# A change to a kernel

A Trainium2 kernel in Tile for eight cores. Each change is traced through the code before it is run; then its result is given, and at the end why.

## The inputs

From the reference program:

~~~python
kernel_name = 'mk_seq_postln_d1_jaxref_r8_bc137d'
~~~

The reference program's inputs, by name, type and shape, before any split over the cores:

~~~text
L0_attn_x: bfloat16 [4, 1024, 128]
L0_attn_W_in: bfloat16 [384, 128]
L0_attn_W_out: bfloat16 [128, 192]
L0_attn_conv_w: bfloat16 [192, 1, 3]
L0_attn_conv_b: bfloat16 [192]
L0_attn_dt_w: bfloat16 [192, 192]
L0_attn_dt_b: bfloat16 [192]
L0_attn_A: bfloat16 [192]
L0_attn_Dp: bfloat16 [192]
L0_ffn_gate_w: bfloat16 [8, 128]
L0_ffn_w1: bfloat16 [8, 128, 128]
L0_ffn_b1: bfloat16 [8, 128]
L0_ffn_w2: bfloat16 [8, 128, 128]
L0_ffn_b2: bfloat16 [8, 128]
L0_ffn_w3: bfloat16 [8, 128, 128]
L0_ffn_b3: bfloat16 [8, 128]
L0_ffn_sw1: bfloat16 [128, 128]
L0_ffn_sb1: bfloat16 [128]
L0_ffn_sw2: bfloat16 [128, 128]
L0_ffn_sb2: bfloat16 [128]
L0_ffn_sw3: bfloat16 [128, 128]
L0_ffn_sb3: bfloat16 [128]
~~~

## The kernel

This version passes the check below.

~~~python
import concourse.tile as tile
from concourse import mybir, bass
from concourse.libnrt import PhysicalAddress, get_fabric, logical_to_physical_core_id
BF = mybir.dt.bfloat16
F32 = mybir.dt.float32
ET = mybir.EngineType
OP = mybir.AluOpType
AF = mybir.ActivationFunctionType
AX = mybir.AxisListType
NARM = 128
def input_shard_spec():
    return {}
def _pa(arm, r):
    base = arm.logical - arm.logical % 8
    return PhysicalAddress.from_phys(
        logical_to_physical_core_id(base + r, arm.node_id_4), node_id=arm.node_id_4
    )
def _mask(a, b):
    return get_fabric().get_dma_mask(a.rid, int(a.se_id), b.rid, int(b.se_id))
def _first(m, n):
    return sum(1 << i for i in [i for i in range(16) if m >> i & 1][:n])
def kernel(tc, ins, outs):
    nc = tc.nc
    out = outs[0]
    I = {k.replace("L0_attn_", "").replace("L0_ffn_", ""): v for k, v in ins.items()}
    xf = I["x"][:, :, :].rearrange("b l d -> (b l) d")
    of = out[:, :, :].rearrange("b l d -> (b l) d")
    act = nc.scalar.activation
    mm = nc.tensor.matmul
    V = nc.vector
    G = nc.gpsimd
    def vec192(ap):
        return ap[:].rearrange("(j p) -> p j", p=96)
    with tc.tile_pool(name="sb", bufs=1) as sb, tc.tile_pool(name="wk", bufs=4) as wk, \
            tc.psum_pool(name="ps", bufs=1) as ps, \
            tc.manual_schedule(engines={ET.PE, ET.Activation, ET.DVE, ET.Pool, ET.SP}):
        nth = [0]
        def psum(tag, dt=F32, cols=512):
            if tag == "h3":
                nth[0] += 1
                tag = "h3" + "abc"[nth[0] % 3]
            return ps.tile([128, cols], dt, name="ps_" + tag, tag=tag, bufs=2 if tag in ("h1", "y") else 1)
        def T(shape, name, dt=BF):
            return sb.tile(shape, dt, name=name)
        xin = T([128, 2, 2, 128], "xin")
        xh = T([2, 128], "xh")
        allo = T([128, 8, 4, 128], "allo")
        car = T([96, 2, 2], "car", F32)
        carr = T([96, 2, 2], "carr", F32)
        cars = T([96, 2], "cars", F32)
        win = T([96, 4, 128], "win")
        cwb = T([128, 192, 3], "cwb")
        dtw = T([96, 2, 192], "dtw")
        wo = T([128, 192], "wo")
        vecs = T([96, 4, 2], "vecs")
        vf = T([96, 4, 2], "vf", F32)
        bcol = T([128, 2, 9], "bcol")
        ge = T([8, 128], "ge")
        gec = T([8, 128], "gec")
        gw = T([128, 8], "gw")
        b2 = T([128, 128], "b2")
        w1 = T([128, 9, 128], "w1")
        w3 = T([128, 9, 128], "w3")
        w2r = T([128, 9, 128], "w2r")
        w2 = T([128, 9, 128], "w2")
        w2m = T([128, 9], "w2m", F32)
        b2r = T([128, 128], "b2r")
        b2m = T([128, 1], "b2m", F32)
        ident = T([128, 128], "ident")
        cen = T([128, 128], "cen")
        zz = T([128, 512], "zz")
        ct = T([128, 512], "ct")
        eps = T([128, 1], "eps", F32)
        def dummies(n, dep=None):
            p = psum("cb")
            for _ in range(n):
                mm(p[:], lhsT=zz[:, 0:128] if dep is None else dep, rhs=zz[:], start=True, stop=True)
        V.memset(xh[:], 0.0)
        G.dma_start(out=cwb[:], in_=I["conv_w"][:, :, :].rearrange("(a e) o k -> a (e o) k", a=1).to_broadcast([128, 192, 3]))
        for arm in tc.SwitchCoreId([ET.SP], n=NARM):
            r = arm.logical % 8
            nc.sync.dma_start(out=xin[:], in_=xf[r * 512:(r + 1) * 512, :].rearrange("(h p s) d -> p h s d", h=2, s=2))
            row = (r + 1) * 512 if r % 2 == 0 else r * 512 - 1
            dst = 1 if r % 2 == 0 else 0
            nc.sync.dma_start(out=xh[dst:dst + 1, :], in_=xf[row:row + 1, :])
        winr = I["W_in"][:, :].rearrange("(j p) d -> p j d", p=96)
        nc.scalar.preload_act_table(AF.Silu)
        nc.scalar.dma_start(out=win[:, 2:4, :], in_=winr[:, 2:4, :])
        nc.scalar.dma_start(out=win[:, 0:2, :], in_=winr[:, 0:2, :])
        V.memset(zz[:], 0.0)
        V.memset(ident[:], 1.0)
        dummies(4)
        G.affine_select(out=ident[:], in_=ident[:], compare_op=OP.is_equal, fill=0.0, base=0,
                        pattern=[[-1, 128]], channel_multiplier=1)
        for i, nm in enumerate(["conv_b", "dt_b", "A", "Dp"]):
            G.dma_start(out=vecs[:, i, :], in_=vec192(I[nm]))
        conv_b, dt_b = vecs[:, 0, :], vecs[:, 1, :]
        Aw, Dp = vf[:, 2, :], vf[:, 3, :]
        nc.sync.dma_start(out=dtw[:], in_=I["dt_w"][:, :].rearrange("(j p) c -> p j c", p=96))
        nc.sync.dma_start(out=wo[:], in_=I["W_out"][:, :])
        nc.sync.dma_start(out=ge[:], in_=I["gate_w"][:, :])
        V.memset(carr[:], 0.0)
        V.memset(eps[:], 1e-5)
        V.memset(b2r[:], 0.0)
        V.memset(ct[:], 1.0)
        wT = T([128, 4, 192], "wT")
        xT = T([128, 514], "xT")
        px = [psum(tag, BF, 1024) for tag in ("h3", "y")]
        for t in range(4):
            nc.tensor.transpose(px[t // 2][:, t % 2 * 128:(t % 2 + 1) * 128], xin[:, t // 2, t % 2, :], ident[:])
        pz = psum("h1", BF, 1024)
        for i in range(2, 4):
            nc.tensor.transpose(pz[:, (i - 2) * 96:(i - 1) * 96], win[:, i, :], ident[:96, :96])
        dummies(1)
        pw = psum("h3", BF, 1024)
        for i in range(2):
            nc.tensor.transpose(pw[:, i * 96:(i + 1) * 96], win[:, i, :], ident[:96, :96])
        nc.tensor.transpose(pw[:, 192:194], xh[:], ident[:2, :2])
        for h, copy in ((0, nc.scalar.copy), (1, nc.vector.tensor_copy)):
            copy(xT[:, 1 + 256 * h:257 + 256 * h].rearrange("d (p s) -> d s p", s=2),
                 px[h][:, 0:256].rearrange("d (s p) -> d s p", s=2))
        V.tensor_copy(out=wT[:, 3, :], in_=pz[:, 0:192])
        for k in (1, 0, 2):
            V.tensor_tensor(out=wT[:, k, :], in0=pw[:, 0:192], in1=cwb[:, :, k], op=OP.mult)
            if k == 1:
                for i in range(2):
                    V.tensor_copy(out=xT[:, 513 * i:513 * i + 1], in_=pw[:, 192 + i:193 + i])
        V.tensor_scalar(out=cen[:], in0=ident[:], scalar1=-1.0 / 128, scalar2=None, op0=OP.add)
        xc = T([96, 2, 512], "xc")
        sz = T([96, 2, 512], "sz")
        dt = T([96, 2, 512], "dt")
        ae = T([96, 2, 512], "ae")
        u = T([96, 2, 512], "u")
        w = T([96, 2, 512], "w")
        cs = T([96, 2, 512], "cs")
        q = T([96, 2, 512], "q")
        y1 = T([96, 2, 512], "y1")
        pp = T([96, 2, 512], "pp")
        dwT = T([96, 2, 192], "dwT")
        woT = T([96, 2, 136], "woT")
        woD = T([96, 2, 136], "woD")
        woC = T([96, 2, 136], "woC")
        for j in range(2):
            p = psum("h3")
            mm(p[:96, :], lhsT=wT[:, 3, j * 96:(j + 1) * 96], rhs=xT[:, 1:513], start=True, stop=True)
            act(sz[:, j, :], p[:96, :], AF.Silu)
        for j in range(2):
            p = psum("h1")
            for k in (1, 0, 2):
                mm(p[:96, :], lhsT=wT[:, k, j * 96:(j + 1) * 96], rhs=xT[:, k:k + 512], start=(k == 1), stop=(k == 2))
            act(xc[:, j, :], p[:96, :], AF.Silu, bias=conv_b[:, j:j + 1])
        pd = psum("cb", BF, 1024)
        for cj in range(2):
            for ej in range(2):
                nc.tensor.transpose(pd[:96, cj * 192 + ej * 96:cj * 192 + (ej + 1) * 96],
                                    dtw[:, ej, cj * 96:(cj + 1) * 96], ident[:96, :96])
        po = psum("y")
        for cj in range(2):
            mm(po[:96, cj * 128:(cj + 1) * 128], lhsT=wo[:, cj * 96:(cj + 1) * 96], rhs=cen[:], start=True, stop=True)
        V.tensor_copy(out=dwT[:], in_=pd[:96, 0:384])
        V.tensor_copy(out=woT[:, :, 0:128], in_=po[:96, 0:256].rearrange("p (j d) -> p j d", j=2))
        V.tensor_copy(out=vf[:], in_=vecs[:])
        gst, gmv = T([8, 6], "gst", F32), T([8, 2], "gmv", F32)
        V.bn_stats(out=gst[:], in_=ge[:])
        V.bn_aggr(out=gmv[:], in_=gst[:])
        V.tensor_scalar(out=gec[:], in0=ge[:], scalar1=gmv[:, 0:1], scalar2=None, op0=OP.subtract)
        for j in range(2):
            p = psum("h1")
            for c in range(2):
                mm(p[:96, :], lhsT=dwT[:, c, j * 96:(j + 1) * 96], rhs=xc[:, c, :], start=(c == 0), stop=(c == 1))
            act(dt[:, j, :], p[:96, :], AF.Softplus, bias=dt_b[:, j:j + 1])
        nc.scalar.preload_act_table_set("natural_log_exp_and_others")
        pg = psum("y", BF, 1024)
        nc.tensor.transpose(pg[:, 0:8], gec[:], ident[:8, :8])
        V.tensor_copy(out=gw[:], in_=pg[:, 0:8])
        pg = psum("h3")
        for j in range(2):
            mm(pg[:96, j * 8:(j + 1) * 8], lhsT=wo[:, j * 96:(j + 1) * 96], rhs=gw[:], start=True, stop=True)
        V.tensor_copy(out=woT[:, :, 128:136], in_=pg[:96, 0:16].rearrange("p (j e) -> p j e", j=2))
        for t, nm in ((w2r, "w2"), (w1, "w1"), (w3, "w3")):
            nc.sync.dma_start(out=t[:, 8, :], in_=I["s" + nm][:, :])
            nc.sync.dma_start(out=t[:, 0:8, :], in_=I[nm][:, :, :].rearrange("e d f -> d e f"))
            if t is w2r:
                G.dma_start(out=b2r[0:8, :], in_=I["b2"][:, :])
                G.dma_start(out=b2r[8:9, :], in_=I["sb2"][:].rearrange("(o f) -> o f", o=1))
        for i, (a, s) in enumerate([("b1", "sb1"), ("b3", "sb3")]):
            G.dma_start(out=bcol[:, i, 0:8], in_=I[a][:, :].rearrange("e f -> f e"))
            G.dma_start(out=bcol[:, i, 8:9], in_=I[s][:].rearrange("(f o) -> f o", o=1))
        cc_cm = tc.collective(replica_groups=[list(range(8))], shared_outs=[carr[:], allo[:]], sems=5)
        cc = cc_cm.__enter__()
        rs = cc.sems[0]
        H = [slice(0, 256), slice(256, 512)]
        for j in range(2):
            G.tensor_tensor(out=pp[:, j, :], in0=xc[:, j, :], in1=sz[:, j, :], op=OP.mult)
            V.tensor_scalar(out=woD[:, j, :], in0=woT[:, j, :], scalar1=Dp[:, j:j + 1], scalar2=None, op0=OP.mult)
        vs = [psum(tag)[:, 0:128] for tag in ("y", "h3", "y", "h3")]
        lg = [psum("h1"), psum("h3")]
        def vo(t):
            return vs[t]
        def lgt(t):
            return lg[t // 2][:, t % 2 * 8:(t % 2 + 1) * 8]
        def out_proj(t, ch, wgt, stop=False):
            for j in range(2):
                mm(vo(t), lhsT=ch[:, j, tok(t)], rhs=wgt[:, j, 0:128], start=False, stop=stop and j == 1)
            for j in range(2):
                mm(lgt(t), lhsT=ch[:, j, tok(t)], rhs=wgt[:, j, 128:136], start=False, stop=stop and j == 1 and t % 2 == 1)
        def tok(t, lo=0):
            return slice(lo + 256 * (t // 2) + t % 2, lo + 256 * (t // 2) + 256, 2)
        for t in range(4):
            mm(vo(t), lhsT=xT[:, tok(t, 1)], rhs=cen[:], start=True, stop=False)
            mm(lgt(t), lhsT=xT[:, tok(t, 1)], rhs=gw[:], start=(t % 2 == 0), stop=False)
        dummies(13)
        for t in range(4):
            out_proj(t, pp, woD)
        dummies(3)
        for j in range(2):
            act(ae[:, j, :], dt[:, j, :], AF.Exp, scale=Aw[:, j:j + 1])
            V.tensor_tensor(out=u[:, j, :], in0=xc[:, j, :], in1=dt[:, j, :], op=OP.mult)
        V.reduce_sum(out=w2m[:], in_=w2r[:], axis=AX.X)
        V.tensor_scalar(out=w2m[:], in0=w2m[:], scalar1=-1.0 / 128, scalar2=None, op0=OP.mult)
        def center(e):
            act(w2[:, e, :], w2r[:, e, :], AF.Identity, bias=w2m[:, e:e + 1])
        for e in range(5):
            center(e)
        for j in range(2):
            for h in range(2):
                V.scalar_tensor_tensor(out=w[:, j, H[h]], in0=u[:, j, H[h]], scalar=1.0, in1=ae[:, j, H[h]],
                                       op0=OP.mult, op1=OP.mult, accum_out=car[:, h, j:j + 1])
            G.tensor_tensor(out=q[:, j, H[0]], in0=ae[:, j, H[0]], in1=sz[:, j, H[0]], op=OP.mult)
        for arm in tc.SwitchCoreId([ET.Pool], n=NARM):
            r = arm.logical % 8
            if r % 2 == 0:
                pa = _pa(arm, r ^ 1)
                cc.remote_dma(carr[:], car[:], remote_sem=rs, pid=pa.pnc, routing_id=pa.rid,
                              dma_engine_mask=_first(_mask(arm.pa, pa), 1))
        for arm in tc.SwitchCoreId([ET.Pool], n=NARM):
            if arm.logical % 2:
                cc.wait_inc(rs, 1, acquire=[carr[:]])
        G.tensor_tensor(out=cars[:], in0=carr[:, 0, :], in1=carr[:, 1, :], op=OP.add)
        for j in range(2):
            G.tensor_tensor(out=q[:, j, H[1]], in0=ae[:, j, H[1]], in1=sz[:, j, H[1]], op=OP.mult)
        for j in range(2):
            act(woC[:, j, :], woT[:, j, :], AF.Copy, scale=cars[:, j:j + 1])
        for e in range(5, 9):
            G.tensor_scalar(out=w2[:, e, :], in0=w2r[:, e, :], scalar1=w2m[:, e:e + 1], scalar2=None, op0=OP.add)
        def scan(j, h):
            V.tensor_tensor_scan(out=cs[:, j, H[h]], data0=w[:, j, H[h]], data1=w[:, j, H[h]],
                                 initial=0.0 if h == 0 else car[:, 0, j:j + 1], op0=OP.add, op1=OP.bypass)
        def y1h(h):
            V.tensor_tensor(out=y1[:, :, H[h]], in0=cs[:, :, H[h]], in1=q[:, :, H[h]], op=OP.mult)
            for t in (2 * h, 2 * h + 1):
                out_proj(t, y1, woT, True)
        def carried(h):
            for t in (2 * h, 2 * h + 1):
                out_proj(t, q, woC)
        class LN:
            def __init__(self, src, dst, nm, rstd=None):
                self.src, self.dst = [p[:, 0:128] for p in src], dst
                self.st = T([128, 2, 6], nm + "st", F32)
                self.mv = T([128, 2, 2], nm + "mv", F32)
                self.lv = T([128, 2], nm + "lv", F32)
                self.rstd = T([128, 2], nm + "rs", F32) if rstd is None else rstd
            def stats(self, on_act=(1,)):
                for t in range(2):
                    if t in on_act:
                        act(junk[:], self.src[t], AF.Square, scale=128 ** -0.5, accum_out=self.mv[:, t, 1:2])
                    else:
                        V.bn_stats(out=self.st[:, t, :], in_=self.src[t])
                        V.bn_aggr(out=self.mv[:, t, :], in_=self.st[:, t, :])
            def scales(self):
                act(self.lv[:], self.mv[:, :, 1], AF.Ln, bias=eps[:])
                act(self.rstd[:], self.lv[:], AF.Exp, scale=-0.5)
            def norm2(self, on_act=(1,)):
                for t in range(2):
                    if t in on_act:
                        act(self.dst[:, t, :], self.src[t], AF.Copy, scale=self.rstd[:, t:t + 1])
                    else:
                        V.tensor_scalar(out=self.dst[:, t, :], in0=self.src[t], scalar1=self.rstd[:, t:t + 1], scalar2=None,
                                        op0=OP.mult)
        junk = T([128, 128], "junk")
        x1 = T([128, 4, 128], "x1")
        rs4 = T([128, 4], "rs4", F32)
        x1T = T([128, 512], "x1T")
        L1 = [LN(vs[2 * h:2 * h + 2], x1[:, 2 * h:2 * h + 2], "a%d" % h, rs4[:, 2 * h:2 * h + 2]) for h in range(2)]
        def x1t(h):
            pt = psum("h1", BF, 1024)
            for t in range(2):
                nc.tensor.transpose(pt[:, t * 128:(t + 1) * 128], x1[:, 2 * h + t, :], ident[:])
            return pt
        yo = T([128, 4, 128], "yo")
        def send():
            for arm in tc.SwitchCoreId([ET.Pool], n=NARM):
                r = arm.logical % 8
                pa = _pa(arm, 0)
                def m(s):
                    k = _mask(_pa(arm, s), pa)
                    return k
                for h in range(2):
                    sl = slice(2 * h, 2 * h + 2)
                    if r != 0:
                        cc.remote_dma(allo[:, r, sl], yo[:, sl], remote_sem=cc.sems[1 + 2 * h + (r > 3)],
                                      pid=pa.pnc, routing_id=pa.rid, dma_engine_mask=m(r))
                    else:
                        for i, (lo, hi) in enumerate(((1, 4), (4, 8))):
                            cc.wait_inc(cc.sems[1 + 2 * h + i], sum(bin(m(s)).count("1") for s in range(lo, hi)),
                                        acquire=[allo[:, lo:hi, sl]])
        ofr = of[:, :].rearrange("(r h p s) d -> p r h s d", p=128, h=2, s=2)
        def store():
            for arm in tc.SwitchCoreId([ET.SP], n=NARM):
                if arm.logical % 8 == 0:
                    own = of[0:512, :].rearrange("(h p s) d -> p h s d", h=2, s=2)
                    yor = yo[:].rearrange("p (h s) d -> p h s d", h=2)
                    for h in range(2):
                        nc.sync.dma_start(out=own[:, h], in_=yor[:, h])
                        for lo, hi in ((1, 4), (4, 8)):
                            nc.sync.dma_start(out=ofr[:, lo:hi, h], in_=allo[:, lo:hi, 2 * h:2 * h + 2])
        bc = [128, 2, 8]
        mx, dl, ex, mk, cf = (T([128, 4, 8], nm, F32) for nm in ("mx", "dl", "ex", "mk", "cf"))
        sm, rsm = T([128, 4], "sm", F32), T([128, 4], "rsm", F32)
        c16 = T([128, 4, 8], "c16")
        def top(h):
            rr = lg[h][:, 0:16].rearrange("p (t e) -> p t e", e=8)
            hs = slice(2 * h, 2 * h + 2)
            for t in range(2):
                V.max(out=mx[:, 2 * h + t, :], in_=rr[:, t, :])
            V.tensor_tensor(out=dl[:, hs], in0=rr, in1=mx[:, hs, 0:1].to_broadcast(bc), op=OP.subtract)
        def top2(h):
            rr = lg[h][:, 0:16].rearrange("p (t e) -> p t e", e=8)
            hs = slice(2 * h, 2 * h + 2)
            V.tensor_tensor(out=mk[:, hs], in0=rr, in1=mx[:, hs, 1:2].to_broadcast(bc), op=OP.is_ge)
        scan(0, 0)
        scan(1, 0)
        carried(0)
        y1h(0)
        L1[0].stats((0, 1))
        L1[0].scales()
        carried(1)
        dummies(4)
        scan(0, 1)
        scan(1, 1)
        L1[0].norm2((0, 1))
        y1h(1)
        pt = x1t(0)
        top(0)
        top2(0)
        L1[1].stats()
        V.tensor_copy(out=x1T[:, H[0]], in_=pt[:, 0:256])
        L1[1].scales()
        top(1)
        dummies(1)
        H3ACT = (7,)
        P, S, g, cbs = {}, {}, {}, {}
        def p1(e, sl=slice(0, 512), tag="h1"):
            P.setdefault(e, [None, None])
            if P[e][0] is None:
                P[e][0] = psum(tag)
            mm(P[e][0][:, sl], lhsT=w1[:, e, :], rhs=x1T[:, sl], start=True, stop=True)
        def p3(e, sl=slice(0, 512)):
            P.setdefault(e, [None, None])
            if P[e][1] is None:
                P[e][1] = psum("h3")
            mm(P[e][1][:, sl], lhsT=w3[:, e, :], rhs=x1T[:, sl], start=True, stop=True)
        p1(0, H[0], "y")
        p3(0, H[0])
        p1(1, H[0])
        V.tensor_tensor(out=dl[:], in0=dl[:], in1=rs4[:].unsqueeze(2).to_broadcast([128, 4, 8]), op=OP.mult)
        L1[1].norm2()
        act(ex[:], dl[:], AF.Exp)
        nc.scalar.preload_act_table(AF.Silu)
        dummies(1)
        pt = x1t(1)
        p3(1, H[0])
        p3(2, H[0])
        top2(1)
        V.reduce_sum(out=sm[:], in_=ex[:], axis=AX.X)
        V.tensor_tensor(out=cf[:], in0=ex[:], in1=mk[:], op=OP.mult)
        V.reciprocal(out=rsm[:], in_=sm[:])
        V.tensor_tensor(out=c16[:], in0=cf[:], in1=rsm[:].unsqueeze(2).to_broadcast([128, 4, 8]), op=OP.mult)
        V.tensor_copy(out=x1T[:, H[1]], in_=pt[:, 0:256])
        V.reduce_sum(out=b2m[:], in_=b2r[:], axis=AX.X)
        G.tensor_scalar(out=b2m[:], in0=b2m[:], scalar1=-1.0 / 128, scalar2=None, op0=OP.mult)
        G.tensor_scalar(out=b2[:], in0=b2r[:], scalar1=b2m[:], scalar2=None, op0=OP.add)
        ys = []
        def yt(t):
            return ys[t]
        def residual(t, tag):
            ys.append(psum(tag)[:, 0:128])
            mm(yt(t), lhsT=x1T[:, t * 128:(t + 1) * 128], rhs=ident[:], start=True, stop=False)
        def bias2(t):
            mm(yt(t), lhsT=ct[:, t * 128:(t + 1) * 128], rhs=b2[:], start=False, stop=False)
        def issue_silu(e):
            S[e] = wk.tile([128, 512], BF, name="s1", tag="s1")
            act(S[e][:], P[e][0][:], AF.Silu, bias=bcol[:, 0, e:e + 1])
        def h3_act(e):
            h3 = wk.tile([128, 512], BF, name="h3e", tag="h3e")
            act(h3[:], P[e][1][:], AF.Identity, bias=bcol[:, 1, e:e + 1])
            P[e] = [P[e][0], h3, P[e][1]]
        def glu(e, sl=slice(0, 512)):
            if e not in g:
                g[e] = wk.tile([128, 512], BF, name="g", tag="g", bufs=9)
            if e in H3ACT:
                V.tensor_tensor(out=g[e][:, sl], in0=P[e][1][:, sl], in1=S[e][:, sl], op=OP.mult)
            else:
                V.scalar_tensor_tensor(out=g[e][:, sl], in0=P[e][1][:, sl], scalar=bcol[:, 1, e:e + 1], in1=S[e][:, sl],
                                       op0=OP.add, op1=OP.mult)
        gc = {}
        def scale(e, eng, sl=slice(0, 512)):
            if e not in gc:
                gc[e] = wk.tile([128, 512], BF, name="gc", tag="gc", bufs=8)
            eng.tensor_tensor(out=gc[e][:, sl], in0=g[e][:, sl], in1=cbs[e][:, sl], op=OP.mult)
        def down(e, tiles=range(4), stop=False):
            for t in tiles:
                mm(yt(t), lhsT=gc.get(e, g[e])[:, t * 128:(t + 1) * 128], rhs=w2[:, e, :], start=False, stop=stop)
        half = [slice(0, 256), slice(256, 512)]
        pc = psum("cb", BF, 1024)
        cbd = T([128, 6, 512], "cbd")
        def bcast(e, dst):
            for t in range(4):
                nc.tensor.transpose(dst[:, t * 128:(t + 1) * 128], c16[:, t, e:e + 1].to_broadcast([128, 128]), ident[:])
        bk = psum("y", BF, 1024)
        bcast(0, bk)
        V.tensor_copy(out=cbd[:, 0, :], in_=bk[:, 0:512])
        p1(0, H[1])
        issue_silu(0)
        for t in range(4):
            nc.tensor.transpose(pc[:8, t * 128:(t + 1) * 128], c16[:, t, :], ident[:])
        V.tensor_copy(out=ct[0:8, :], in_=pc[:8, 0:512])
        for e in (1, 2, 3, 5, 4):
            nc.sync.dma_start(out=cbd[:, e, :], in_=ct[e:e + 1, :].unsqueeze(1).to_broadcast([1, 128, 512]))
        for e in range(6):
            cbs[e] = cbd[:, e, :]
        p1(1, H[1])
        issue_silu(1)
        p3(0, H[1])
        glu(0)
        scale(0, G)
        p1(2)
        issue_silu(2)
        p3(1, H[1])
        bk = psum("cb", BF, 1024)
        for e in (6, 7):
            cbs[e] = bk[:, (e - 6) * 512:(e - 5) * 512]
        bcast(6, cbs[6])
        residual(0, "y")
        bias2(0)
        glu(1)
        scale(1, G)
        p1(3)
        issue_silu(3)
        p3(2, H[1])
        bcast(7, cbs[7])
        glu(2)
        p1(4)
        issue_silu(4)
        p3(3)
        glu(3)
        p1(5)
        issue_silu(5)
        p3(4)
        glu(4)
        residual(1, "y")
        bias2(1)
        for h in range(2):
            for e in (2, 3, 4):
                scale(e, G, half[h])
        p1(6)
        issue_silu(6)
        p3(5)
        glu(5)
        p1(7)
        issue_silu(7)
        p3(6)
        glu(6)
        p1(8)
        issue_silu(8)
        p3(7)
        h3_act(7)
        down(0, (0, 1))
        p3(8)
        down(1, (0, 1))
        nc.scalar.preload_act_table_set("natural_log_exp_and_others")
        for t in (2, 3):
            residual(t, "h1")
            bias2(t)
        down(0, (2, 3))
        down(1, (2, 3))
        A, B = (0, 1), (2, 3)
        scale(5, V, half[0])
        scale(6, V, half[0])
        glu(8, half[0])
        glu(7, half[0])
        scale(5, V, half[1])
        scale(7, V, half[0])
        scale(6, V, half[1])
        down(2, A)
        down(5, A)
        down(3, A)
        down(6, A)
        for t in A:
            down(4, (t,))
            down(8, (t,))
            down(7, (t,), True)
        L2 = [LN([yt(2 * h), yt(2 * h + 1)], yo[:, 2 * h:2 * h + 2], "b%d" % h) for h in range(2)]
        L2[0].stats()
        L2[0].scales()
        glu(7, half[1])
        down(2, B)
        down(5, B)
        down(6, B)
        down(3, B)
        down(4, B)
        glu(8, half[1])
        scale(7, V, half[1])
        for t in B:
            down(8, (t,))
            down(7, (t,), True)
        L2[0].norm2()
        L2[1].stats()
        L2[1].scales()
        L2[1].norm2()
        send()
        store()
        cc_cm.__exit__(None, None, None)
~~~

## The check

Each version is built for the chip and then run in the instruction-level simulator with its race detector on. The run must end, and the outputs must be finite and agree with the reference within bounds. A version can fail by a data race, a semaphore race, a deadlock, NaN or inf, wrong values, a read of memory that it has not written, or a refusal by the build. The simulator fills memory that was never written with NaN and refuses most reads of bytes that still belong to an earlier tile. Tile gives a tile its slot at its first write; tiles of one tag take their slots in the order in which the code first writes them, while other ready work may be reordered; a deadlock over slots is found when the kernel is built.

## Change 1, to the kernel above

~~~diff
--- before.py
+++ after.py
@@ -29,8 +29,6 @@
     mm = nc.tensor.matmul
     V = nc.vector
     G = nc.gpsimd
-    def vec192(ap):
-        return ap[:].rearrange("(j p) -> p j", p=96)
     with tc.tile_pool(name="sb", bufs=1) as sb, tc.tile_pool(name="wk", bufs=4) as wk, \
             tc.psum_pool(name="ps", bufs=1) as ps, \
             tc.manual_schedule(engines={ET.PE, ET.Activation, ET.DVE, ET.Pool, ET.SP}):
@@ -45,15 +43,17 @@
         xin = T([128, 2, 2, 128], "xin")
         xh = T([2, 128], "xh")
         allo = T([128, 8, 4, 128], "allo")
-        car = T([96, 2, 2], "car", F32)
-        carr = T([96, 2, 2], "carr", F32)
-        cars = T([96, 2], "cars", F32)
+        car = T([128, 3], "car", F32)
+        carr = T([128, 3], "carr", F32)
+        cars = T([128, 2], "cars", F32)
+        fold = T([128, 128], "fold", F32)
+        shift = T([128, 128], "shift", F32)
         win = T([96, 4, 128], "win")
         cwb = T([128, 192, 3], "cwb")
         dtw = T([96, 2, 192], "dtw")
         wo = T([128, 192], "wo")
-        vecs = T([96, 4, 2], "vecs")
-        vf = T([96, 4, 2], "vf", F32)
+        vr = T([4, 192], "vr")
+        vf = T([128, 2, 4], "vf", F32)
         bcol = T([128, 2, 9], "bcol")
         ge = T([8, 128], "ge")
         gec = T([8, 128], "gec")
@@ -93,9 +93,8 @@
         G.affine_select(out=ident[:], in_=ident[:], compare_op=OP.is_equal, fill=0.0, base=0,
                         pattern=[[-1, 128]], channel_multiplier=1)
         for i, nm in enumerate(["conv_b", "dt_b", "A", "Dp"]):
-            G.dma_start(out=vecs[:, i, :], in_=vec192(I[nm]))
-        conv_b, dt_b = vecs[:, 0, :], vecs[:, 1, :]
-        Aw, Dp = vf[:, 2, :], vf[:, 3, :]
+            G.dma_start(out=vr[i:i + 1, :], in_=I[nm][:].rearrange("(o c) -> o c", o=1))
+        conv_b, dt_b, Aw, Dp = (vf[:, :, i] for i in range(4))
         nc.sync.dma_start(out=dtw[:], in_=I["dt_w"][:, :].rearrange("(j p) c -> p j c", p=96))
         nc.sync.dma_start(out=wo[:], in_=I["W_out"][:, :])
         nc.sync.dma_start(out=ge[:], in_=I["gate_w"][:, :])
@@ -126,57 +125,73 @@
                 for i in range(2):
                     V.tensor_copy(out=xT[:, 513 * i:513 * i + 1], in_=pw[:, 192 + i:193 + i])
         V.tensor_scalar(out=cen[:], in0=ident[:], scalar1=-1.0 / 128, scalar2=None, op0=OP.add)
-        xc = T([96, 2, 512], "xc")
-        sz = T([96, 2, 512], "sz")
-        dt = T([96, 2, 512], "dt")
-        ae = T([96, 2, 512], "ae")
-        u = T([96, 2, 512], "u")
-        w = T([96, 2, 512], "w")
-        cs = T([96, 2, 512], "cs")
-        q = T([96, 2, 512], "q")
-        y1 = T([96, 2, 512], "y1")
-        pp = T([96, 2, 512], "pp")
-        dwT = T([96, 2, 192], "dwT")
-        woT = T([96, 2, 136], "woT")
-        woD = T([96, 2, 136], "woD")
-        woC = T([96, 2, 136], "woC")
+        xc, sz, dt, ae, u, w, cs, q, y1, pp = (T([128, 768], nm) for nm in ("xc", "sz", "dt", "ae", "u", "w", "cs", "q", "y1", "pp"))
+        dwT = T([128, 2, 192], "dwT")
+        woT = T([128, 2, 136], "woT")
+        woD = T([128, 2, 136], "woD")
+        woC = T([128, 2, 136], "woC")
+        COL = [slice(0, 512), slice(512, 768)]
+        LOW = [slice(0, 64), slice(64, 128)]
+        def proj(p, j, ks):
+            for k in ks:
+                st = dict(start=(k == ks[0]), stop=(k == ks[-1]))
+                lo = min(k, 2) if k < 3 else 1
+                if j == 0:
+                    mm(p[:], lhsT=wT[:, k, 0:128], rhs=xT[:, lo:lo + 512], **st)
+                else:
+                    for h in range(2):
+                        mm(p[LOW[h], 0:256], lhsT=wT[:, k, 128:192], rhs=xT[:, lo + 256 * h:lo + 256 * h + 256], **st)
         for j in range(2):
             p = psum("h3")
-            mm(p[:96, :], lhsT=wT[:, 3, j * 96:(j + 1) * 96], rhs=xT[:, 1:513], start=True, stop=True)
-            act(sz[:, j, :], p[:96, :], AF.Silu)
+            proj(p, j, (3,))
+            act(sz[:, COL[j]], p[:, 0:512 - 256 * j], AF.Silu)
+        pv = psum("cb", BF, 1024)
+        nc.tensor.transpose(pv[:, 0:4], vr[:, 0:128], ident[:4, :4])
+        for h in range(2):
+            nc.tensor.transpose(pv[LOW[h], 4:8], vr[:, 128:192], ident[:4, :4])
+        V.tensor_copy(out=vf[:], in_=pv[:, 0:8].rearrange("p (j i) -> p j i", i=4))
         for j in range(2):
             p = psum("h1")
-            for k in (1, 0, 2):
-                mm(p[:96, :], lhsT=wT[:, k, j * 96:(j + 1) * 96], rhs=xT[:, k:k + 512], start=(k == 1), stop=(k == 2))
-            act(xc[:, j, :], p[:96, :], AF.Silu, bias=conv_b[:, j:j + 1])
+            proj(p, j, (1, 0, 2))
+            act(xc[:, COL[j]], p[:, 0:512 - 256 * j], AF.Silu, bias=conv_b[:, j:j + 1])
         pd = psum("cb", BF, 1024)
-        for cj in range(2):
-            for ej in range(2):
-                nc.tensor.transpose(pd[:96, cj * 192 + ej * 96:cj * 192 + (ej + 1) * 96],
-                                    dtw[:, ej, cj * 96:(cj + 1) * 96], ident[:96, :96])
+        for ej in range(2):
+            nc.tensor.transpose(pd[:, ej * 96:(ej + 1) * 96], dtw[:, ej, 0:128], ident[:96, :96])
+            for h in range(2):
+                nc.tensor.transpose(pd[LOW[h], 192 + ej * 96:192 + (ej + 1) * 96], dtw[:, ej, 128:192], ident[:96, :96])
+        def wo_times(p, rhs, n):
+            mm(p[:, 0:n], lhsT=wo[:, 0:128], rhs=rhs, start=True, stop=True)
+            for h in range(2):
+                mm(p[LOW[h], n:2 * n], lhsT=wo[:, 128:192], rhs=rhs, start=True, stop=True)
         po = psum("y")
-        for cj in range(2):
-            mm(po[:96, cj * 128:(cj + 1) * 128], lhsT=wo[:, cj * 96:(cj + 1) * 96], rhs=cen[:], start=True, stop=True)
-        V.tensor_copy(out=dwT[:], in_=pd[:96, 0:384])
-        V.tensor_copy(out=woT[:, :, 0:128], in_=po[:96, 0:256].rearrange("p (j d) -> p j d", j=2))
-        V.tensor_copy(out=vf[:], in_=vecs[:])
+        wo_times(po, cen[:], 128)
+        V.tensor_copy(out=dwT[:], in_=pd[:, 0:384].rearrange("p (j e) -> p j e", j=2))
+        V.tensor_copy(out=woT[:, :, 0:128], in_=po[:, 0:256].rearrange("p (j d) -> p j d", j=2))
+        for i in range(2):
+            G.tensor_tensor(out=fold[:, LOW[i]], in0=ident[:, 0:64], in1=ident[:, 64:128], op=OP.add)
+        G.memset(shift[:, 0:64], 0.0)
+        G.tensor_copy(out=shift[:, 64:128], in_=ident[:, 0:64])
         gst, gmv = T([8, 6], "gst", F32), T([8, 2], "gmv", F32)
         V.bn_stats(out=gst[:], in_=ge[:])
         V.bn_aggr(out=gmv[:], in_=gst[:])
         V.tensor_scalar(out=gec[:], in0=ge[:], scalar1=gmv[:, 0:1], scalar2=None, op0=OP.subtract)
-        for j in range(2):
-            p = psum("h1")
-            for c in range(2):
-                mm(p[:96, :], lhsT=dwT[:, c, j * 96:(j + 1) * 96], rhs=xc[:, c, :], start=(c == 0), stop=(c == 1))
-            act(dt[:, j, :], p[:96, :], AF.Softplus, bias=dt_b[:, j:j + 1])
+        p = psum("h1")
+        mm(p[:], lhsT=dwT[:, 0, 0:128], rhs=xc[:, 0:512], start=True, stop=False)
+        for h in range(2):
+            mm(p[:, 256 * h:256 * h + 256], lhsT=dwT[LOW[h], 1, 0:128], rhs=xc[LOW[h], 512:768], start=False, stop=h == 1)
+        act(dt[:, COL[0]], p[:], AF.Softplus, bias=dt_b[:, 0:1])
+        p = psum("h1")
+        for h in range(2):
+            mm(p[LOW[h], 0:256], lhsT=dwT[:, 0, 128:192], rhs=xc[:, 256 * h:256 * h + 256], start=True, stop=False)
+            mm(p[LOW[h], 0:256], lhsT=dwT[LOW[h], 1, 128:192], rhs=xc[LOW[h], 512:768], start=False, stop=True)
+        act(dt[:, COL[1]], p[:, 0:256], AF.Softplus, bias=dt_b[:, 1:2])
         nc.scalar.preload_act_table_set("natural_log_exp_and_others")
         pg = psum("y", BF, 1024)
         nc.tensor.transpose(pg[:, 0:8], gec[:], ident[:8, :8])
         V.tensor_copy(out=gw[:], in_=pg[:, 0:8])
         pg = psum("h3")
-        for j in range(2):
-            mm(pg[:96, j * 8:(j + 1) * 8], lhsT=wo[:, j * 96:(j + 1) * 96], rhs=gw[:], start=True, stop=True)
-        V.tensor_copy(out=woT[:, :, 128:136], in_=pg[:96, 0:16].rearrange("p (j e) -> p j e", j=2))
+        wo_times(pg, gw[:], 8)
+        V.tensor_copy(out=woT[:, :, 128:136], in_=pg[:, 0:16].rearrange("p (j e) -> p j e", j=2))
         for t, nm in ((w2r, "w2"), (w1, "w1"), (w3, "w3")):
             nc.sync.dma_start(out=t[:, 8, :], in_=I["s" + nm][:, :])
             nc.sync.dma_start(out=t[:, 0:8, :], in_=I[nm][:, :, :].rearrange("e d f -> d e f"))
@@ -191,7 +206,7 @@
         rs = cc.sems[0]
         H = [slice(0, 256), slice(256, 512)]
         for j in range(2):
-            G.tensor_tensor(out=pp[:, j, :], in0=xc[:, j, :], in1=sz[:, j, :], op=OP.mult)
+            G.tensor_tensor(out=pp[:, COL[j]], in0=xc[:, COL[j]], in1=sz[:, COL[j]], op=OP.mult)
             V.tensor_scalar(out=woD[:, j, :], in0=woT[:, j, :], scalar1=Dp[:, j:j + 1], scalar2=None, op0=OP.mult)
         vs = [psum(tag)[:, 0:128] for tag in ("y", "h3", "y", "h3")]
         lg = [psum("h1"), psum("h3")]
@@ -199,11 +214,13 @@
             return vs[t]
         def lgt(t):
             return lg[t // 2][:, t % 2 * 8:(t % 2 + 1) * 8]
-        def out_proj(t, ch, wgt, stop=False):
-            for j in range(2):
-                mm(vo(t), lhsT=ch[:, j, tok(t)], rhs=wgt[:, j, 0:128], start=False, stop=stop and j == 1)
-            for j in range(2):
-                mm(lgt(t), lhsT=ch[:, j, tok(t)], rhs=wgt[:, j, 128:136], start=False, stop=stop and j == 1 and t % 2 == 1)
+        def out_proj(t, ch, wgt, stop=False, js=(0, 1)):
+            h, o = t // 2, t % 2
+            lw = [(ch[:, tok(t)], wgt[:, 0]), (ch[LOW[h], 512 + o:768:2], wgt[LOW[h], 1])]
+            for j in js:
+                mm(vo(t), lhsT=lw[j][0], rhs=lw[j][1][:, 0:128], start=False, stop=stop and j == js[-1])
+            for j in js:
+                mm(lgt(t), lhsT=lw[j][0], rhs=lw[j][1][:, 128:136], start=False, stop=stop and j == js[-1] and t % 2 == 1)
         def tok(t, lo=0):
             return slice(lo + 256 * (t // 2) + t % 2, lo + 256 * (t // 2) + 256, 2)
         for t in range(4):
@@ -214,19 +231,20 @@
             out_proj(t, pp, woD)
         dummies(3)
         for j in range(2):
-            act(ae[:, j, :], dt[:, j, :], AF.Exp, scale=Aw[:, j:j + 1])
-            V.tensor_tensor(out=u[:, j, :], in0=xc[:, j, :], in1=dt[:, j, :], op=OP.mult)
+            act(ae[:, COL[j]], dt[:, COL[j]], AF.Exp, scale=Aw[:, j:j + 1])
+            V.tensor_tensor(out=u[:, COL[j]], in0=xc[:, COL[j]], in1=dt[:, COL[j]], op=OP.mult)
         V.reduce_sum(out=w2m[:], in_=w2r[:], axis=AX.X)
         V.tensor_scalar(out=w2m[:], in0=w2m[:], scalar1=-1.0 / 128, scalar2=None, op0=OP.mult)
         def center(e):
             act(w2[:, e, :], w2r[:, e, :], AF.Identity, bias=w2m[:, e:e + 1])
         for e in range(5):
             center(e)
-        for j in range(2):
-            for h in range(2):
-                V.scalar_tensor_tensor(out=w[:, j, H[h]], in0=u[:, j, H[h]], scalar=1.0, in1=ae[:, j, H[h]],
-                                       op0=OP.mult, op1=OP.mult, accum_out=car[:, h, j:j + 1])
-            G.tensor_tensor(out=q[:, j, H[0]], in0=ae[:, j, H[0]], in1=sz[:, j, H[0]], op=OP.mult)
+        H = [slice(0, 256), slice(256, 512), slice(512, 768)]
+        for i in (0, 1, 2):
+            V.scalar_tensor_tensor(out=w[:, H[i]], in0=u[:, H[i]], scalar=1.0, in1=ae[:, H[i]],
+                                   op0=OP.mult, op1=OP.mult, accum_out=car[:, i:i + 1])
+        for i in (0, 2):
+            G.tensor_tensor(out=q[:, H[i]], in0=ae[:, H[i]], in1=sz[:, H[i]], op=OP.mult)
         for arm in tc.SwitchCoreId([ET.Pool], n=NARM):
             r = arm.logical % 8
             if r % 2 == 0:
@@ -236,20 +254,19 @@
         for arm in tc.SwitchCoreId([ET.Pool], n=NARM):
             if arm.logical % 2:
                 cc.wait_inc(rs, 1, acquire=[carr[:]])
-        G.tensor_tensor(out=cars[:], in0=carr[:, 0, :], in1=carr[:, 1, :], op=OP.add)
-        for j in range(2):
-            G.tensor_tensor(out=q[:, j, H[1]], in0=ae[:, j, H[1]], in1=sz[:, j, H[1]], op=OP.mult)
-        for j in range(2):
-            act(woC[:, j, :], woT[:, j, :], AF.Copy, scale=cars[:, j:j + 1])
+        G.tensor_tensor(out=cars[:, 0:1], in0=carr[:, 0:1], in1=carr[:, 1:2], op=OP.add)
+        pcar = psum("cb")
+        mm(pcar[:, 0:1], lhsT=shift[:], rhs=car[:, 2:3], start=True, stop=False)
+        mm(pcar[:, 0:1], lhsT=fold[:], rhs=carr[:, 2:3], start=False, stop=True)
+        G.tensor_tensor(out=q[:, H[1]], in0=ae[:, H[1]], in1=sz[:, H[1]], op=OP.mult)
+        act(woC[:, 0, :], woT[:, 0, :], AF.Copy, scale=cars[:, 0:1])
+        nc.scalar.copy(cars[:, 1:2], pcar[:, 0:1])
+        act(woC[:, 1, :], woT[:, 1, :], AF.Copy, scale=cars[:, 1:2])
         for e in range(5, 9):
             G.tensor_scalar(out=w2[:, e, :], in0=w2r[:, e, :], scalar1=w2m[:, e:e + 1], scalar2=None, op0=OP.add)
-        def scan(j, h):
-            V.tensor_tensor_scan(out=cs[:, j, H[h]], data0=w[:, j, H[h]], data1=w[:, j, H[h]],
-                                 initial=0.0 if h == 0 else car[:, 0, j:j + 1], op0=OP.add, op1=OP.bypass)
-        def y1h(h):
-            V.tensor_tensor(out=y1[:, :, H[h]], in0=cs[:, :, H[h]], in1=q[:, :, H[h]], op=OP.mult)
-            for t in (2 * h, 2 * h + 1):
-                out_proj(t, y1, woT, True)
+        def scan(i):
+            V.tensor_tensor_scan(out=cs[:, H[i]], data0=w[:, H[i]], data1=w[:, H[i]],
+                                 initial=car[:, 0:1] if i == 1 else 0.0, op0=OP.add, op1=OP.bypass)
         def carried(h):
             for t in (2 * h, 2 * h + 1):
                 out_proj(t, q, woC)
@@ -328,18 +345,25 @@
             rr = lg[h][:, 0:16].rearrange("p (t e) -> p t e", e=8)
             hs = slice(2 * h, 2 * h + 2)
             V.tensor_tensor(out=mk[:, hs], in0=rr, in1=mx[:, hs, 1:2].to_broadcast(bc), op=OP.is_ge)
-        scan(0, 0)
-        scan(1, 0)
+        def first(x):
+            return x[:].rearrange("p (i f) -> p i f", f=256)[:, 0:3:2, :]
+        scan(0)
+        scan(2)
         carried(0)
-        y1h(0)
+        V.tensor_tensor(out=first(y1), in0=first(cs), in1=first(q), op=OP.mult)
+        for t in (0, 1):
+            out_proj(t, y1, woT, True)
         L1[0].stats((0, 1))
         L1[0].scales()
         carried(1)
+        for t in (2, 3):
+            out_proj(t, y1, woT, False, (1,))
         dummies(4)
-        scan(0, 1)
-        scan(1, 1)
+        scan(1)
         L1[0].norm2((0, 1))
-        y1h(1)
+        V.tensor_tensor(out=y1[:, H[1]], in0=cs[:, H[1]], in1=q[:, H[1]], op=OP.mult)
+        for t in (2, 3):
+            out_proj(t, y1, woT, True, (0,))
         pt = x1t(0)
         top(0)
         top2(0)
~~~

### Trace

1. The diff, in order.
   - `vec192` goes; `car`, `carr`, `cars` become [128,3], [128,3], [128,2]; `fold`, `shift` (F32) are new; `vecs` becomes `vr` [4,192]; `vf` becomes [128,2,4].
   - Four row DMAs fill `vr`.
   - Channel tiles become [128,768]: columns 0:512 hold channels 0–127. Columns 512:768 hold channels 128–191, tokens 0–255 on partitions 0–63 and 256–511 on 64–127.
   - `proj`, `pv` (tag cb), `pd`, `wo_times`, and the two dt products are rewritten.
   - `out_proj` gains `js` and K=64 operands.
   - `w`, `q`, the carry exchange, `pcar` (tag cb), the scans and the y1 order are rewritten.

2. Who writes `vf`? Four DMAs write `vr[i:i+1, :]`, i=0..3. `nc.tensor.transpose(pv[:, 0:4], vr[:, 0:128], ident[:4, :4])` gives [128,4]; the h loop fills `pv[LOW[h], 4:8]` for both halves. All 8 columns × 128 partitions are written before `V.tensor_copy(out=vf[:], ...)`. That copy precedes the first bias use, `conv_b[:, j:j+1]`, and `conv_b = vf[:, :, 0]` is [128,2]. Complete.

3. `proj` by hand. k=3 gives lo=1, the old `xT[:, 1:513]`; k=0,1,2 give lo=k. For j=1, h=1, k=2 the columns are 258:514, the last legal one being 513. Does the start of h=1 clear the partial sum of h=0? The halves are partitions 0–63 and 64–127, and the Trainium skill's PSUM page says `first_mm` clears per bank × 32-partition quadrant, so quadrants 0–1 and 2–3 stay independent. `p[:, 0:256]` is read fully written.

4. `pd` and `wo_times`. `pd[:, 0:192]` receives channels 0–127 and `pd[LOW[h], 192:384]` channels 128–191, so `dwT[:, 0, e]` and `dwT[LOW[h], 1, e]` hold dt_w[e,c]. In `wo_times` the later start clears bits and leaves data; nothing accumulates afterwards. With n=8, columns 0:16 are written and read. Values agree.

5. Carry algebra. `shift[k, 64+i]` is 1 at k=i, so the first product puts `car[i, 2]` on partition 64+i, the first-half total needed by the second half. `fold[k,m]` is 1 where k mod 64 = m mod 64, so the second product adds both halves from the preceding core. Even cores keep `carr` zero from `V.memset(carr[:], 0.0)`. For j=0, `cars[:, 0:1]` is the sum of both half totals, and `scan(1)` starts from `car[:, 0:1]`. The scan of column block 2 starts at 0 on both halves; `woC[:, 1]` supplies the rest. Correct.

6. Operand legality there: `fold`, `shift`, `car`, `carr` are all F32 in SBUF; `pcar` is read by `nc.scalar.copy`, which may read PSUM; Pool touches SBUF only. `car` columns 0,1,2 are all produced by `accum_out=car[:, i:i+1]` before the remote DMA.

7. Could `pcar` deadlock tag cb, which has one slot? Its predecessor is `dummies(3)`, on PE alone. PE needs `car` (DVE) and `carr` (Pool wait). ACT runs `woC[:, 0, :]`, then the copy; PE's later `dummies(4)` waits for that copy. ACT's copy needs only the `pcar` products, earlier in PE order. No cycle.

8. y1 order. `first(x)` takes blocks 0 and 2. Tiles 0,1 read `y1[:, tok(t)]` (columns below 256) and `y1[0:64, 512+o:768:2]`; both are written. Tiles 2,3 with `(1,)` read `y1[64:128, 512+o:768:2]`, also written. After `scan(1)`, `(0,)` reads columns 256:512. Every product is added once, and the stop comes last.

9. K=64 products: which row tiles do they occupy? In `out_proj`, `LOW[h]` with h = t//2 puts tiles 0,1 on rows 0–63 and tiles 2,3 on rows 64–127. Their banks are `vs[0..3]`, all distinct, and `lg[0]` for h=0, `lg[1]` for h=1. No bank receives both 64-row tiles. That suspicion closes.

10. The same question for dt, second block:
   `mm(p[LOW[h], 0:256], lhsT=dwT[LOW[h], 1, 128:192], rhs=xc[LOW[h], 512:768], ...)`. Row tile 0 writes partitions 0–63, row tile 64 writes partitions 64–127: one bank but disjoint quadrants.

11. The first dt block:
   `mm(p[:], lhsT=dwT[:, 0, 0:128], ..., start=True, stop=False)`, then for h in 0,1
   `mm(p[:, 256 * h:256 * h + 256], lhsT=dwT[LOW[h], 1, 0:128], rhs=xc[LOW[h], 512:768], ...)`.
   - h=0: rows 0–63, output partitions 0–127, columns 0:256.
   - h=1: rows 64–127, output partitions 0–127, columns 256:512.
   `p` is one h1 bank of 2 KiB (512 fp32), so both writes touch the same bank in all four quadrants. The row groups differ, so the two can stream through the array together. The Trainium skill's TensorE page gives about 4 ns between such starts, against 256 columns of streaming.
   Do disjoint columns save it? The PSUM page says software must keep different row tiles off one bank at once, and that two such TensorE writes in one bank × quadrant raise `PSUM_COLLISION` at four or more fp32 columns; here there are 256.
   Does a wait stand between them? Both are PE instructions, adjacent in program order, with no read by another engine between them, and two PE instructions' accesses to one tile receive queue order only. The K=128 product precedes both and separates nothing. Nothing orders them.

12. Remaining places: SBUF per partition shrinks on the ten large tiles (2048 to 1536 bytes each), against 1024 bytes for `fold` and `shift`. The new `H` keeps `H[0]` and `H[1]`, so later uses hold. The remote send still uses one engine and `wait_inc(rs, 1, ...)`.

13. Weighing. Arithmetic, slots and initialisation close. The one standing fault is step 11: on every schedule, two K=64 products from row tiles 0 and 64 write one bank across the same quadrants, back to back. If the race detector models row tiles, the forecast is a PSUM bank conflict in the first dt product; if it treats PE as strictly ordered, the numbers come out right and the version would pass.

Verdict before the run: it fails with a data race (chance of passing: 40 in 100).

### Result

The version failed with a data race.

~~~text
concourse.bass_interp.WorkerRaceCondition: Worker process crashed during simulation: 1 (exit code 1), 2 (exit code 1), 3 (exit code 1), 4 (exit code 1), 5 (exit code 1), 6 (exit code 1), 7 (exit code 1), 8 (exit code 1)
Worker 1 raised bass_rust.PsumBankConflict: PSUM bank conflict (core 0): PE WRITE(ps_h1_504) and the earlier PE WRITE(ps_h1_504) both use PSUM bank 5, partitions 0-31, and nothing orders them: the earlier instruction is PE instruction #80 and engine PE is only synchronized with PE instructions through #70. PSUM collision: two Tensor Engine matmuls from different row tiles (stationary operands at SBUF partitions 0 and 64, tiling mode 64x128) write the same PSUM bank quadrant (partitions 0-127 and 0-127) without ordering. The PE array runs different row tiles of one tiling mode concurrently; on  [cut]
Prior Instruction I-506 :  PE Matmult wait:S[Activation_88]>=5 out=[dt.float32@ps_h1_504_set:[[512, 128], [1, 256]]] in=[dt.bfloat16@xc_443_set+512:[[768, 64], [1, 256]], dt.bfloat16@dwT_453_set+192:[[384, 64], [1, 128]]] start_tensor_calc=False stop_tensor_calc=False tile_size=(64, 128) tile_position=(0, 0) ldweights=False  layer=timed_kernel
Current Instruction I-507 :  PE Matmult out=[dt.float32@ps_h1_504_set+256:[[512, 128], [1, 256]]] in=[dt.bfloat16@xc_443_set+49664:[[768, 64], [1, 256]], dt.bfloat16@dwT_453_set+24768:[[384, 64], [1, 128]]] start_tensor_calc=False stop_tensor_calc=True tile_size=(64, 128) tile_position=(64, 0) ldweights=False  update:S[PE_88]+=3 layer=timed_kernel
Prior Instruction Traceback:
File "kernel.py", line 181, in kernel
mm(p[:, 256 * h:256 * h + 256], lhsT=dwT[LOW[h], 1, 0:128], rhs=xc[LOW[h], 512:768], start=False, stop=h == 1)
~~~

## Trying a fix

Step 11 found this fault. Instructions I-506 and I-507 are its h=0 and h=1 products into `ps_h1_504`, bank 5, at tile positions (0, 0) and (64, 0); the conflict is PE #80's, with PE synchronized only through #70. Each half needs its own bank.

~~~diff
--- before.py
+++ after.py
@@ -176,9 +176,9 @@
         V.bn_aggr(out=gmv[:], in_=gst[:])
         V.tensor_scalar(out=gec[:], in0=ge[:], scalar1=gmv[:, 0:1], scalar2=None, op0=OP.subtract)
-        p = psum("h1")
-        mm(p[:], lhsT=dwT[:, 0, 0:128], rhs=xc[:, 0:512], start=True, stop=False)
         for h in range(2):
-            mm(p[:, 256 * h:256 * h + 256], lhsT=dwT[LOW[h], 1, 0:128], rhs=xc[LOW[h], 512:768], start=False, stop=h == 1)
-        act(dt[:, COL[0]], p[:], AF.Softplus, bias=dt_b[:, 0:1])
+            p = psum("h1")
+            mm(p[:, 0:256], lhsT=dwT[:, 0, 0:128], rhs=xc[:, 256 * h:256 * h + 256], start=True, stop=False)
+            mm(p[:, 0:256], lhsT=dwT[LOW[h], 1, 0:128], rhs=xc[LOW[h], 512:768], start=False, stop=True)
+            act(dt[:, 256 * h:256 * h + 256], p[:, 0:256], AF.Softplus, bias=dt_b[:, 0:1])
         p = psum("h1")
         for h in range(2):
~~~

The two 64-row products now write separate `h1` tiles, live in separate banks. The third `h1` tile, for the second dt block, reuses a slot only after its Softplus read, which orders row tile 64 behind row tile 0. Its own halves use disjoint quadrants, and `out_proj` keeps one 64-row tile per bank. No tag grows, and the slot waits run along program order without a cycle. The remaining risk is a hidden fault in the carry exchange or numerical bounds. Chance of passing: 80 in 100.

The patched version passed the check.

The run confirms that separate `h1` tiles end the conflict; nothing was run on a chip. This cures the fault and keeps the 64-row products. It gives up the single Softplus over 512 columns and makes the third `h1` tile wait for the first Softplus. "Each half needs its own bank" is too strong: a wait between the two products, or zero-padded 128-row operands, would also do. The second dt block, `out_proj` and the carry exchange, unchanged, passed in the same run.

## Why change 1 failed

The rule that decides the case comes from both the skill page on PSUM and the message: different row tiles of one tiling mode may not write one bank × quadrant together. Before the change, the dt products contracted 96 rows, all from partition 0, so they had a single row position and queue order was enough.

The fault is real on the chip: the PSUM page records `PSUM_COLLISION`, error 1004, for such writes at four or more fp32 columns; here there are 256.

The trace in hindsight. Step 11 decided the case, and it holds. Step 7 is wrong in a detail: it calls the wait for `carr` a Pool wait, but `cc.wait_inc` only declares the count and holds no engine, and the later reads of `carr` on Pool and PE wait for it themselves. Its finding of no cycle does not depend on that.

The first result settles the doubt left in step 13: the detector models row tiles and does not accept PE queue order between them. That run stopped before it could test steps 9 and 10. The patched version leaves both places as they were and passes. So the check accepts row tiles 0 and 64 of `out_proj` in distinct banks, and the disjoint quadrants of the second dt block.

The trace named no second fault, and the passing run shows none.

To carry over. When a change puts matmuls of one tiling mode on different row tiles, as here with operands at partitions 0 and 64, check that no two of them write the same PSUM bank and quadrant unless something makes the later one wait for the earlier; disjoint columns and PE program order do not protect them.
